# A change to a kernel

A Trainium2 kernel in raw Bass. Each change is traced through the code before it is run; then its result is given, and at the end why.

## The inputs

From the reference program:

~~~python
kernel_name = 'mk_gnn_resnorm_d2_gnn_r8_6b9563'
~~~

The reference program's inputs, by name, type and shape:

~~~text
x: float32 [6250, 96]
src: int32 [206250]
dst: int32 [206250]
edge_attr_4: float32 [206250, 4]
L0_gnn_W_node: float32 [96, 96]
L0_gnn_b_node: float32 [96]
L0_gnn_g_node: float32 [96]
L0_gnn_beta_node: float32 [96]
L0_gnn_W_edge: float32 [4, 96]
L0_gnn_b_edge: float32 [96]
L0_gnn_g_edge: float32 [96]
L0_gnn_beta_edge: float32 [96]
L0_gnn_W_msg: float32 [288, 96]
L0_gnn_b_msg: float32 [96]
L0_gnn_g_msg: float32 [96]
L0_gnn_beta_msg: float32 [96]
L1_gnn_W: float32 [3, 96, 96]
L1_gnn_att_src: float32 [3, 4, 24]
L1_gnn_att_dst: float32 [3, 4, 24]
L1_gnn_bias: float32 [3, 96]
~~~

## The kernel

This version passes the check below. Parts that the changes do not touch are left out, as marked.

~~~python
from contextlib import ExitStack
import concourse.bass as bass
from concourse import mybir
ALU = mybir.AluOpType
ACT = mybir.ActivationFunctionType
AX = mybir.AxisListType
F32 = mybir.dt.float32
I32 = mybir.dt.int32
BF16 = mybir.dt.bfloat16
P = 128
N, E, D, DE = 6250, 206250, 96, 4
LAYERS, H = 3, 4
C = D // H
EPS = 1e-5
SLOPE = 0.2
GAIN = 1 / SLOPE - 1
TPG = 7
GE = P * TPG
NG = -(-E // GE)
EPAD = NG * GE
NT = -(-N // P)
NPAD = NT * P
RING = 8
ERING = RING
# ... lines 25 to 28 left out
LEAD_M = 0
WA = 32
NWA = NPAD // WA
SPARE_A = 2
SPARE_M = 2
TW = D + 1 + H
WX = TW + H
MW = D + 1
ROW_A = D + 4
ROW_B = D
TBW = WA + 5
PARTS = [(0, 0), (1, 0), (2, 0), (0, 1), (1, 1), (0, 2)]
KE = len(PARTS) * DE
KD = KE + 2
# ... lines 43 to 54 left out
LISTW = 64
AT_A, AT_M = 0, 4 * len(QUADS_A)
TOP = 2 * (NWA + SPARE_A) * ROW_A
BACK, STEPS_AT = 4, 6
PAIRS = NG * NWA // 2 + 2
LIST = -(-PAIRS // P) * P
CH = 512
FULL = E // CH
SPAN = 8
SURE = 4
KG = -(-NG // P)
MASKED = -1e30
# ... lines 67 to 73 stand in the diff
            return ctx.enter_context(nc.sbuf_tensor(name, shape, dt))
        def dram(name, shape, dt=F32):
            return nc.dram_tensor(name, shape, dt).ap()
        names = []
        def sem(name):
            names.append(name)
            return ctx.enter_context(nc.semaphore(name))
        table_m = dram("table_m", (NPAD, D))
        table_a = dram("table_a", (NPAD, TW))
        steps = dram("steps", (LIST, LISTW), I32)
        b_dram = dram("b_dram", (3, NPAD, D), BF16)
        edge_parts = dram("edge_parts", (KD, EPAD), BF16)
        iota = sb("iota", [P, 2 * P])
        part = sb("part", [P, 1])
        part_i = sb("part_i", [P, 4], I32)
        ident = sb("ident", [P, P])
        ones = sb("ones", [P, P])
        dstf = sb("dstf", [P, (NG + 1) * TPG])
        ctl = sb("ctl", [1, 8], I32)
# ... lines 93 to 96 left out
        rows = sb("rows", [P, RING, TPG, TW])
        XT = sb("XT", [D + 1, NPAD])
        xn = sb("xn", [P, NT, D])
        big = sb("big", [P, (NWA + SPARE_A) * ROW_A])
        w_all = sb("w_all", [D + 1, LAYERS, WX])
        bias_all = sb("bias_all", [D, LAYERS])
        w_l = sb("w_l", [D + 1, WX])
        bias_l = sb("bias_l", [D, 1])
        small = sb("small", [P, 64])
        rowsb = sb("rowsb", [P, 8, D])
        work = sb("work", [P, 8008])
        lnst = sb("lnst", [P, NT, 6])
        lnmv = sb("lnmv", [P, NT, 2])
        lnr = sb("lnr", [P, NT])
# ... lines 111 to 117 stand in the diff
        s_a = sem("s_a")
        s_p = sem("s_p")
        s_q = sem("s_q")
        wt = dict(
            Wn=sb("sWn", [D, D]), W1=sb("sW1", [D, D]), W2=sb("sW2", [D, D]), W3=sb("sW3", [D, D]),
 cols=sb("cols", [D, 8]),
            We6=sb("sWe6", [KE, D]), We_b=sb("sWe_b", [KE, D], BF16),
            WT=sb("sWT", [D, LAYERS, D]), att=sb("att", [D, LAYERS, 2 * H]),
        )
        cols = wt["cols"]
        W3s = sb("W3s", [D + 1, D])
# ... lines 129 to 135 stand in the diff
                dve.wait_ge(counted, 2 * k + 1)
                if k < 2:
                    dve.tensor_tensor(v, v, p, ALU.subtract).then_inc(counted, 1)
                    dve.wait_ge(counted, 2 * k + 2)
        def column(v):
# ... lines 141 to 147 stand in the diff
        s_split = sem("s_split")
        s_parts = sem("s_parts")
        s_dst = sem("s_dst")
        s_digit = sem("s_digit")
        DSEG = EPAD // P
        dst_c, dst_d = (rows[:].rearrange("p r j c -> p (r j c)")[:, k * DSEG:(k + 1) * DSEG].bitcast(I32) for k in range(2))
# ... lines 154 to 196 stand in the diff
                          allow_small_or_imprecise_dtypes=True).then_inc(s_iota, 1)
# ... lines 198 to 207 stand in the diff
                dve.wait_ge(s_const, 1)
                dve.memset(w_all[D:D + 1, :, D:D + 1], 1.0)
# ... lines 210 to 214 left out
                dve.tensor_scalar(small[:, 6:7], part[:], float(KE + 1), None, ALU.is_equal).then_inc(s_const, 1)
                dve.wait_ge(s_const, 2)
# ... lines 217 to 226 left out
                dve.tensor_tensor(small[:, 2:3], small[:, 2:3], small[:, 6:7], ALU.add).then_inc(s_const, 1)
                dve.wait_ge(s_const, 4)
                dve.scalar_tensor_tensor(select[:, :, 0:WA], select[:, :, 0:WA], float(WA), n_of, ALU.mult, ALU.add)
# ... lines 230 to 235 stand in the diff
                        dve.wait_ge(s_digit, 2)
# ... lines 237 to 278 stand in the diff
                    n += 1
                    ins.then_inc(s_d, 1)
                    dve.wait_ge(s_d, n)
                view = dstf[:, TPG:].rearrange("p (g j) -> p g j", j=TPG)
                dve.tensor_reduce(gmm[:, 0, :], view, AX.X, ALU.min)
                dve.tensor_reduce(gmm[:, 1, :], view, AX.X, ALU.max).then_inc(s_red, 1)
# ... lines 285 to 291 left out
                last_group = dstf[:, NG * TPG:(NG + 1) * TPG]
                link(dve.scalar_tensor_tensor(last_group, small[:, 24:24 + TPG], PADDED, last_group, ALU.mult, ALU.add))
# ... lines 294 to 301 stand in the diff
                link(dve.tensor_copy(lo_hi[:, KG:], lo_hi_i[:, KG:]))
                link(dve.tensor_scalar(lo_hi[:, KG:], lo_hi[:, KG:], 1.0, None, ALU.add))
                link(dve.scalar_tensor_tensor(lo_hi[:, 0:KG], lo_hi[:, KG:], float(WA), lo_hi[:, 0:KG], ALU.mult, ALU.add))
                for k in range(KG):
                    dve.tensor_scalar(spread[:, k, 0, :], ones[:], lo_hi[:, KG + k:KG + k + 1], None, ALU.mult)
# ... lines 307 to 314 stand in the diff
                dve.wait_ge(s_ends, 2)
                link(dve.tensor_scalar(small[0:1, 25:26], small[0:1, 24:25], 3.0, None, ALU.add))
                link(dve.tensor_scalar(small[0:1, 24:25], small[0:1, 24:25], 1.0 - 2 * SURE, None, ALU.add))
                link(dve.tensor_copy(ctl[0:1, 6:8], small[0:1, 24:26]))
                dve.tensor_scalar(ctl[0:1, 0:1], ctl[0:1, 6:7], 1, None, ALU.arith_shift_right)
                link(dve.tensor_scalar(ctl[0:1, 5:6], ctl[0:1, 7:8], 8, None, ALU.arith_shift_right))
# ... lines 321 to 348 stand in the diff
                    return v.unsqueeze(1).broadcast_to([P, STEPS_AT, NG])
                chunks = dve.value_load(ctl[0:1, 1:2], min_val=1, max_val=LIST // P)
                with dve.Fori(0, chunks) as c:
                    n = 0
                    def link(ins):
                        nonlocal n
                        n += 1
                        ins.then_inc(s_l, 1)
                        dve.wait_ge(s_l, OPS * c + n)
                    OPS = 15
                    link(dve.tensor_tensor(hit, over_steps(endv[:, 0, :]), over_groups(of["q"]), ALU.is_le))
                    link(dve.tensor_reduce(of["group"], hit, AX.X, ALU.add))
                    link(dve.tensor_tensor(hit, over_steps(iota[:, 0:NG]), over_groups(of["group"]), ALU.is_equal))
                    link(dve.tensor_tensor(hit, hit, over_steps(endv[:, 1, :]), ALU.mult))
                    link(dve.tensor_reduce(of["base"], hit, AX.X, ALU.add))
                    link(dve.scalar_tensor_tensor(of["base"], of["q"], float(WA), of["base"], ALU.mult, ALU.add))
                    dve.tensor_scalar(of["group"], of["group"], float(NG - 1), None, ALU.min)
                    link(dve.tensor_scalar(of["base"], of["base"], float(NPAD), 0.0, ALU.min, ALU.max))
                    dve.tensor_copy(int_of["group"], of["group"])
                    link(dve.tensor_copy(int_of["base"], of["base"]))
                    dve.tensor_scalar(int_of["ring"], int_of["group"], RING - 1, None, ALU.bitwise_and)
                    dve.tensor_scalar(int_of["window"], int_of["base"], 5, None, ALU.arith_shift_right)
                    link(dve.tensor_scalar(int_of["table"], int_of["base"], WA - 1, None, ALU.bitwise_and))
                    for f, of_int in (("window", "window"), ("table", "table"), ("shift", "table")):
                        dve.tensor_copy(of[f], int_of[of_int])
                    dve.tensor_copy(of["node"], of["base"])
                    link(dve.tensor_copy(of["slot"], int_of["ring"]))
                    dve.tensor_scalar(of["eslot"], of["slot"], float(GE), None, ALU.mult)
                    dve.tensor_scalar(of["ready"], of["group"], 1.0, float(TPG), ALU.add, ALU.mult)
                    dve.tensor_scalar(of["row"], of["window"], float(ROW_A), None, ALU.mult)
                    link(dve.tensor_scalar(of["parts"], of["window"], float(ROW_B), None, ALU.mult))
                    dve.tensor_scalar(of["slot"], of["slot"], float(TPG * TW), None, ALU.mult)
                    link(dve.tensor_scalar(of["table"], of["table"], float(TBW), None, ALU.mult))
# ... lines 382 to 386 left out
                    link(dve.tensor_copy(got_i, got))
                    dve.sem_inc(s_rec, 1)
# ... lines 389 to 475 stand in the diff
        e_in = work[0:KE, 0:SPAN * CH].bitcast(BF16).rearrange("p (b n) -> p b n", b=2)
        relu_u = work[0:D, 4704:4704 + 4 * CH].rearrange("p (b n) -> p b n", b=4)
        estat = big[0:D, 0:(FULL + 1) * 6].rearrange("p (n s) -> p n s", s=6)
        s_ein = [sem(f"s_ein{b}") for b in range(2)]
        s_u = sem("s_u")
# ... lines 481 to 484 left out
        s_nodes = sem("s_nodes")
        lift_n = sb("lift_n", [D, D + 1])
# ... lines 487 to 507 stand in the diff
                def chunk(b, j, k, n=CH):
                    pe.matmul(bank(k % 4, D, n), wt["We_b"][:], e_in[:, b, j * CH:j * CH + n],
                              start=True, stop=True).then_inc(s_u, 1)
                for b in range(2):
                    pe.wait_ge(s_ein[b], 16)
# ... lines 513 to 533 left out
            def _(act):
                def chunk(k, n=CH):
                    nc.scalar.activation(relu_u[:, k % 4, 0:n], bank(k % 4, D, n), ACT.Relu,
                                         bias=cols[:, 3:4]).then_inc(s_ru, 1)
# ... lines 538 to 545 left out
                with act.Fori(1, FULL // 8) as i:
                    for j in range(8):
                        act.wait_ge(s_u, 8 * i + j + 1)
                        act.wait_ge(s_st, 8 * i + (j - 3))
                        chunk(j)
                for k in range(FULL // 8 * 8, FULL + 1):
                    act.wait_ge(s_u, k + 1)
                    act.wait_ge(s_st, k - 3)
                    chunk(k, CH if k < FULL else TAIL)
                act.wait_ge(s_ew, 3)
# ... lines 556 to 561 stand in the diff
                last.then_inc(s_nodes, 1)
                dve.wait_ge(s_nodes, 1)
                dve.bn_aggr(small[0:D, 42:44], lnst[0:D, 0:NB, :].rearrange("p n s -> p (n s)")).then_inc(s_nodes, 1)
                dve.wait_ge(s_nodes, 2)
                dve.tensor_scalar(small[0:D, 43:44], small[0:D, 43:44], EPS, None, ALU.add).then_inc(s_nodes, 1)
# ... lines 567 to 569 left out
                dve.tensor_tensor(small[0:D, 43:44], small[0:D, 43:44], cols[:, 1:2], ALU.mult).then_inc(s_nodes, 1)
# ... lines 571 to 592 left out
                dve.tensor_scalar(W3s[0:D, :], wt["W3"][:], small[0:D, 39:40], None, ALU.mult)
# ... lines 594 to 710 left out
                def _(dve):
                    emit.vector_first(dve)
                    take_pairs(dve, emit.vector_quads, emit.vector(dve))
                @block.scalar
                def _(act):
                    act.preload_act_table(ACT.Exp)
                    take_pairs(act, emit.scalar_quads, emit.scalar(act))
                @block.tensor
                def _(pe):
                    emit.tensor_first(pe)
                    take_pairs(pe, emit.tensor_quads, emit.tensor(pe))
# ... lines 722 to 789 left out
                    dve.tensor_scalar(b_low, b_all[:, bass.ds(at("parts", 0) + ROW_B, D)],
                                      selects[0:3 * WA, bass.ds(at("table", 0) + WA + 1, 1)], None, ALU.mult).then_inc(s["low_ready"], 1)
                    dve.wait_ge(s["low_ready"], q + 1)
                    dve.scalar_tensor_tensor(b_win[:, par], b_all[:, bass.ds(at("parts", 0), D)],
                                             selects[0:3 * WA, bass.ds(at("table", 0) + WA, 1)], b_low,
                                             ALU.mult, ALU.add).then_inc(s["win_ready"], 1)
                def match(q, par, at):
                    d = dstf[:, bass.ds(at("ready", 0), TPG)]
                    dve.scalar_tensor_tensor(eq[:, par], d.unsqueeze(2).broadcast_to([P, TPG, WA]), base_w[:, bass.ds(at("window", 0), 1)],
                                             iota[:, bass.ds(at("shift", 0), WA)].unsqueeze(1).broadcast_to([P, TPG, WA]),
                                             ALU.subtract, ALU.is_equal).then_inc(s["eq_ready"], 1)
# ... lines 801 to 895 left out
            def _(pool):
                pool.memset(acc_m, 0.0)
            @block.vector
            def _(dve):
                dve.memset(rr[:, :, :, D:MW], 1.0)
                dve.memset(square_sums, 0.0)
                dve.memset(uT[D:D + 1], 1.0)
                dve.memset(b_stack[:, NWA:, :], 0.0)
# ... lines 904 to 921 left out
        locmax, alone, shift = (small[:, 48 + 2 * k:50 + 2 * k] for k in range(3))
        neg, fall, keep, both = (small[:, 8 + 4 * k:12 + 4 * k].rearrange("p (s k) -> p s k", s=2) for k in range(4))
# ... lines 924 to 961 left out
                    dve.scalar_tensor_tensor(ne, d, big[:, bass.ds(at("row", 0) + BASE, 1)],
                                             selects[:, bass.ds(at("table", 0), WA)].unsqueeze(1).broadcast_to([P, TPG, WA]),
                                             ALU.subtract, ALU.not_equal).then_inc(s["ne_ready"], 1)
# ... lines 965 to 1081 left out
        CHUNKED = 3
        chunks = [list(range(b, min(NB, b + CHUNKED))) for b in range(0, NB, CHUNKED)]
# ... lines 1084 to 1196 left out
                def link(ins):
                    nonlocal n
                    n += 1
                    ins.then_inc(s_d3, 1)
                    dve.wait_ge(s_d3, n)
# ... lines 1202 to 1253 left out
            def _(pool):
                for v in cleared:
                    pool.sem_clear(v)
                pool.memset(big[:, STACK_AT:], 0.0).then_inc(s_zero, 1)
                pool.wait_ge(s_sums, NB)
                pool.memset(big[:, 0:STACK_AT], 0.0).then_inc(s_zero, 1)
                pool.wait_ge(s_zero, 2)
                pool.iota(acc[:, :, BASE], [[WA, NWA + SPARE_A]], base=0, channel_multiplier=0,
                          allow_small_or_imprecise_dtypes=True).then_inc(s_zero, 1)
            @block.sync
            def _(sp):
                for c in range(NCH):
                    t0, t1 = span(c)
                    sp.wait_ge(s_first, chunks[c][-1] + 1)
                    sp.dma_start(table_rows[:, t0:t1, :], stage[:, t0:t1, 0:TW]).then_inc(s_first_table, 16)
                sp.wait_ge(s_first_table, 16 * NCH)
        b_sems = {n: sem(n) for n in ("s_weights", "s_rden", "s_fold", "s_fold_pool", "s_turn", "s_x", "s_product", "s_stage", "s_table")}
        Attention.cleared_within = tuple(b_sems.values())
        with nc.Fori(0, LAYERS - 1) as l:
            edge_block(QUADS_A, AT_A, table_a, TW, False, Attention, l + 1)
            with nc.Block() as block:
                @block.gpsimd
                def _(pool):
                    pool.wait_ge(b_sems["s_rden"], 3)
                    for c in range(NCH):
                        fold(pool, c, (QUARTERS - 1,)).then_inc(b_sems["s_fold_pool"], 1)
                    for v in (*cleared, *a_sems.values()):
                        pool.sem_clear(v)
# ... lines 1282 to 1302 left out
                def _(dve):
                    divisors(dve, b_sems["s_rden"])
                    dve.memset(acc[:, :, NEGMAX], FLOOR)
                    for c in range(NCH + 2):
                        if c < NCH:
                            fold(dve, c, range(QUARTERS - 1)).then_inc(b_sems["s_fold"], 1)
                        if c >= 2:
                            dve.wait_ge(b_sems["s_stage"], chunks[c - 2][-1] + 1)
                            logits(dve, c - 2)
                @block.tensor
                def _(pe):
                    def turn(b):
# ... lines 1315 to 1318 left out
                        ts = tiles[b]
# ... lines 1320 to 1332 left out
                def _(sp):
                    for c in range(NCH):
                        t0, t1 = span(c)
                        sp.wait_ge(b_sems["s_stage"], chunks[c][-1] + 1)
                        sp.dma_start(table_rows[:, t0:t1, :], stage[:, t0:t1, 0:TW]).then_inc(b_sems["s_table"], 16)
                    sp.wait_ge(b_sems["s_table"], 16 * NCH)
# ... lines 1339 to 1351 left out
        with nc.Block() as block:
            @block.tensor
            def _(pe):
                pe.matmul(ps[:, 0, 0:D], ones[0:1, :], rowsb[0:1, 1, :], start=True, stop=True).then_inc(s_row, 1)
            @block.gpsimd
            def _(pool):
                pool.wait_ge(s_row, 2)
                for c in range(NCH):
                    t0, t1 = span(c)
                    v = folded[:, t0:t1, :]
                    pool.wait_ge(s_last, c + 1)
                    pool.tensor_tensor(v, v, rowsb[:, 6, :].unsqueeze(1).broadcast_to([P, t1 - t0, D]), ALU.add).then_inc(s_biased, 1)
                    pool.wait_ge(s_biased, 2 * c + 1)
                    pool.tensor_scalar(v, v, 0.0, None, ALU.max).then_inc(s_biased, 1)
                    pool.wait_ge(s_biased, 2 * c + 2)
                    pool.tensor_tensor(xn[:, t0:t1, :], xn[:, t0:t1, :], v, ALU.add).then_inc(s_res, 1)
            @block.scalar
            def _(act):
                nc.scalar.activation(rowsb[:, 7, 0:1], ones[:, 0:1], ACT.Sqrt)
                for c in range(NCH):
                    t0, t1 = span(c)
                    act.wait_ge(s_var5, c + 1)
                    nc.scalar.activation(lnr[:, t0:t1], lnr[:, t0:t1], ACT.Sqrt).then_inc(s_root5, 1)
                    act.wait_ge(s_scaled5, c + 1)
                    for t in range(t0, t1):
                        last = nc.scalar.activation(xn[:, t, :], xn[:, t, :], ACT.Identity, bias=lnshift[:, t:t + 1], scale=lnr[:, t:t + 1])
                    last.then_inc(s_fin, 1)
# ... lines 1379 to 1381 left out
                def link(ins):
                    nonlocal n
                    n += 1
                    ins.then_inc(s_d5, 1)
                    dve.wait_ge(s_d5, n)
# ... lines 1387 to 1412 left out
            def _(sp):
                for c in range(NCH):
                    t0, t1 = span(c)
                    whole = min(t1, NT - 1)
                    sp.wait_ge(s_fin, c + 1)
                    if whole > t0:
                        sp.dma_start(out[t0 * P:whole * P, :].rearrange("(t p) c -> p t c", p=P), xn[:, t0:whole, :]).then_inc(s_out, 16)
                    if t1 == NT:
                        sp.dma_start(out[(NT - 1) * P:N, :], xn[0:N - (NT - 1) * P, NT - 1, :]).then_inc(s_out, 16)
                sp.wait_ge(s_out, 16 * OUTS)
_RENAME = dict(
    Wn="L0_gnn_W_node", bn="L0_gnn_b_node", gn="L0_gnn_g_node", betan="L0_gnn_beta_node",
# ... lines 1425 to 1431 stand in the diff
    import concourse.bacc as _bacc
    from concourse import mybir as _mybir
    from concourse.bass_utils import run_bass_kernel_spmd as _run
    given = {k: _np.ascontiguousarray(inputs[v]) for k, v in _RENAME.items()}
    x = _np.ascontiguousarray(inputs["x"])
    given["x"] = x
    given["xT"] = _np.concatenate([x.T, _np.zeros((D, NPAD - N), x.dtype)], axis=1)
    source, target = _np.asarray(inputs["src"]), _np.asarray(inputs["dst"])
# ... lines 1440 to 1445 stand in the diff
    nc = _bacc.Bacc("TRN2", target_bir_lowering=False, num_devices=1)
    arrays, args = {}, []
# ... lines 1448 to 1455 left out
~~~

## The check

Each version is built for the chip and then run in the instruction-level simulator with its race detector on. The run must end, and the outputs must be finite and agree with the reference within bounds. A version can fail by a data race, a semaphore race, a deadlock, NaN or inf, wrong values, a read of memory that it has not written, or a refusal by the build. The simulator fills memory that was never written with NaN and refuses most reads of bytes that still belong to an earlier tile. The race detector takes semaphore waits and drains, with what follows from them, as order. Queue order serves between TensorE's matmuls and transposes, except in the row-tile case below; on another engine it does not order a compute instruction's write after an earlier compute instruction's read, whatever the distance. It also counts as data races, when nothing orders them, two engines on one PSUM bank and 32-partition quadrant, reads included; two matmuls from different row tiles of one tiling mode into one bank and quadrant; and two Pool instructions in which different Q7 cores both read or both write the same 16 partitions, the cores being counted from each operand's start partition. A wait on an engine's compute instruction covers its earlier compute instructions. Most reads of SBUF or PSUM bytes last written under another tensor's name are refused, padding included.

## Change 1, to the kernel above

~~~diff
--- before.py
+++ after.py
@@ -67,7 +67,7 @@
 FLOOR = 1e20
 PENALTY = 3e30
 PADDED = 1e9
-def gnn_kernel(nc, x, xT, src, dst, edgeT, Wn, bn, gn, betan, We, be, ge, betae,
+def gnn_kernel(nc, x, xT, src, dst, dstg, edgeT, Wn, bn, gn, betan, We, be, ge, betae,
                Wm, bm, gm, betam, Wl, WlT, att_src, att_dst, bias, out):
     with ExitStack() as ctx:
         def sb(name, shape, dt=F32):
@@ -111,7 +111,8 @@
         ps = ctx.enter_context(nc.psum_tensor("ps", [P, 8, 512], F32))
         def bank(b, rows_, cols):
             return ps[0:rows_, b, 0:cols]
-        s_load = sem("s_load")
+        s_e, s_dsti, s_we, s_cols, s_xw, s_late, s_ctl, s_xmem, s_xin = (
+            sem(n) for n in ("s_e", "s_dsti", "s_we", "s_cols", "s_xw", "s_late", "s_ctl", "s_xmem", "s_xin"))
         s_iota = sem("s_iota")
         s_const = sem("s_const")
         s_v = sem("s_v")
@@ -129,7 +130,6 @@
         pick = sb("pick", [KD, D], BF16)
         node_fix = sb("node_fix", [D + 1, D])
         sum_fix = sb("sum_fix", [D + 1, D])
-        LOADS = 13 + 2 * H
         def split(dve, counted, v, parts):
             for k, p in enumerate(parts):
                 dve.tensor_copy(p, v).then_inc(counted, 1)
@@ -141,7 +141,6 @@
             return v.rearrange("(c o) -> c o", o=1)
         def row(v):
             return v.rearrange("(o c) -> o c", o=1)
-        LOADED = 16 * (13 + 6 + 2 + 1 + 2 * H + len(PARTS))
         SEG = EPAD * DE // P
         e_all = big[:, 2432:2432 + SEG]
         e_part = [big[:, 9488 + k * SEG // 2:9488 + (k + 1) * SEG // 2].bitcast(BF16) for k in range(3)]
@@ -154,43 +153,84 @@
         digits = [big[:, k * (DSEG + 1) // 2:(k + 1) * (DSEG + 1) // 2].bitcast(BF16)[:, 0:DSEG] for k in range(2)]
         def edge_view(v):
             return v.rearrange("c (a n) -> (c a) n", n=SEG)
+        lo_hi = small[:, 8:8 + 2 * KG]
+        lo_hi_i = sb("lohi", [P, 2 * KG], I32)
+        gmm = work[:, 2048:2048 + 2 * NG].rearrange("p (k g) -> p k g", k=2)
+        tri = work[:, 2560:2560 + KG * NG].rearrange("p (k g) -> p k g", k=KG)
+        eye = work[:, 3072:3072 + KG * NG].rearrange("p (k g) -> p k g", k=KG)
+        spread = work[:, 3584:3584 + KG * 2 * P].rearrange("p (k v m) -> p k v m", k=KG, v=2)
+        endv = work[:, 4608:4608 + 2 * NG].rearrange("p (v g) -> p v g", v=2)
+        hit = work[:, 6400:6400 + STEPS_AT * NG].rearrange("p (s g) -> p s g", s=STEPS_AT)
+        got = work[:, 6144:6144 + LISTW]
+        got_i = work[:, 6144 + LISTW:6144 + 2 * LISTW].bitcast(I32)
+        FIELDS = ("q", "group", "base", "ready", "slot", "eslot", "row", "table", "window", "parts", "shift", "node")
+        of = {f: work[:, 5120 + 8 * k:5120 + 8 * k + STEPS_AT] for k, f in enumerate(FIELDS)}
+        INTS = ("group", "ring", "base", "window", "table")
+        int_of = {f: work[:, 5632 + 8 * k:5632 + 8 * k + STEPS_AT].bitcast(I32) for k, f in enumerate(INTS)}
+        s_red, s_tr, s_mm, s_ends, s_rec, s_sent, s_d, s_l = (
+            sem(n) for n in ("s_red", "s_tr", "s_mm", "s_ends", "s_rec", "s_sent", "s_d", "s_l"))
+        sizes = [min(P, NG - k * P) for k in range(KG)]
+        nfT = XT[0:D, :]
+        acc_m = big[0:MW, 0:NPAD + WA]
+        STACK_AT = NPAD + WA
+        EDGES_AT = STACK_AT + (NWA + SPARE_A) * ROW_B // 2
+        b_all = big[0:3 * WA, STACK_AT:EDGES_AT].bitcast(BF16)
+        b_stack = b_all.rearrange("p (w c) -> p w c", c=ROW_B)
+        stage_m = rows[:].rearrange("p r j c -> p (r j c)")[:, 0:NT * D].rearrange("p (t c) -> p t c", c=D)
+        b_rows = xn[:].rearrange("p t c -> p (t c)").rearrange("p (t c) -> p t c", c=D)
+        b_part = [v.bitcast(BF16).rearrange("p (t c) -> p t c", c=D) for v in (
+            big[:, 2432:2432 + NT * D // 2], big[:, 4784:4784 + NT * D // 2], big[:, 7136:7136 + NT * D // 2])]
+        lift = sb("lift", [D, D + 1])
+        s_c1 = sem("s_c1")
+        s_t1 = sem("s_t1")
+        s_t2 = sem("s_t2")
+        s_tab = sem("s_tab")
+        s_w = sem("s_w")
+        s_n = sem("s_n")
+        s_nf = sem("s_nf")
+        s_bsplit = sem("s_bsplit")
+        s_sent_b = sem("s_sent_b")
+        s_stack = sem("s_stack")
+        TB = 4
+        NB = -(-NT // TB)
+        tiles = [list(range(b * TB, min(NT, b * TB + TB))) for b in range(NB)]
+        def load(eng, to, of, counted):
+            eng.dma_start(to, of).then_inc(counted, 16)
+        spare_w = work[0:KE, 1700:1700 + D]
         with nc.Block() as block:
             @block.sync
             def _(sp):
                 dsti = work[:, 0:NG * TPG].bitcast(I32)
+                load(sp, e_all, edge_view(edgeT), s_e)
+                load(sp, dsti, dstg, s_dsti)
+                load(sp, dst_c, dst.rearrange("(p n) -> p n", p=P), s_dst)
                 with nc.allow_non_contiguous_dma(reason="columns of channels"):
-                    sp.dma_start(dst_c, dst.rearrange("(p n) -> p n", p=P)).then_inc(s_dst, 16)
-                    sp.dma_start(dsti.rearrange("p (g j) -> p g j", j=TPG),
-                                 dst.rearrange("(g p j) -> p g j", p=P, j=TPG)).then_inc(s_load, 16)
-                    sp.dma_start(XT[0:D, :], xT).then_inc(s_load, 16)
-                    sp.dma_start(xn[:, 0:NT - 1, :], x[0:(NT - 1) * P, :].rearrange("(t p) c -> p t c", p=P)).then_inc(s_load, 16)
-                    sp.dma_start(wt["Wn"][:], Wn).then_inc(s_load, 16)
-                    for k in range(3):
-                        sp.dma_start(wt[f"W{k + 1}"][:], Wm[k * D:(k + 1) * D, :]).then_inc(s_load, 16)
                     for k in range(len(PARTS)):
-                        sp.dma_start(wt["We6"][k * DE:(k + 1) * DE, :], We).then_inc(s_load, 16)
-                    sp.dma_start(e_all, edge_view(edgeT)).then_inc(s_load, 16)
-                    sp.dma_start(wt["WT"][:], WlT.rearrange("l o i -> o l i")).then_inc(s_load, 16)
-                    sp.dma_start(bias_all[:], bias.rearrange("l c -> c l")).then_inc(s_load, 16)
-                    sp.dma_start(rowsb[D:D + 1, 0, :], row(bm)).then_inc(s_load, 16)
-                    sp.dma_start(rowsb[0:1, 1, :], bias[LAYERS - 1:LAYERS, :]).then_inc(s_load, 16)
+                        load(sp, wt["We6"][k * DE:(k + 1) * DE, :], We, s_we)
                     for k, v in enumerate((bn, gn, betan, be, ge, betae, gm, betam)):
-                        sp.dma_start(cols[:, k:k + 1], column(v)).then_inc(s_load, 16)
-                    sp.wait_ge(s_const, 1)
-                    sp.dma_start(w_all[0:D, :, 0:D], Wl.rearrange("l i o -> i l o")).then_inc(s_load, 16)
-                    sp.dma_start(xn[0:N - (NT - 1) * P, NT - 1, :], x[(NT - 1) * P:N, :]).then_inc(s_load, 16)
-                    for h in range(H):
-                        for k, v in enumerate((att_src, att_dst)):
-                            sp.dma_start(wt["att"][h * C:(h + 1) * C, :, k * H + h:k * H + h + 1],
-                                         v[:, h, :].rearrange("l (c o) -> c l o", o=1)).then_inc(s_load, 16)
-                for k in range(2):
-                    sp.wait_ge(s_digit, 2 * k + 2)
-                    sp.dma_start(edge_parts[KE + k:KE + k + 1, :].rearrange("c (p n) -> (c p) n", p=P), digits[k]).then_inc(s_parts, 16)
+                        load(sp, cols[:, k:k + 1], column(v), s_cols)
+                    load(sp, bias_all[:], bias.rearrange("l c -> c l"), s_cols)
+                    load(sp, rowsb[D:D + 1, 0, :], row(bm), s_cols)
+                    load(sp, rowsb[0:1, 1, :], bias[LAYERS - 1:LAYERS, :], s_cols)
                 for e in range(3):
                     sp.wait_ge(s_split, 1 + 2 * e)
                     for k, (of_e, _) in enumerate(PARTS):
                         if of_e == e:
                             sp.dma_start(edge_view(edge_parts[k * DE:(k + 1) * DE, :]), e_part[e]).then_inc(s_parts, 16)
+                for k in range(2):
+                    sp.wait_ge(s_digit, 2 * k + 2)
+                    sp.dma_start(edge_parts[KE + k:KE + k + 1, :].rearrange("c (p n) -> (c p) n", p=P), digits[k]).then_inc(s_parts, 16)
+                sp.wait_ge(s_t2, NB)
+                sp.dma_start(table_m.rearrange("(t p) c -> p t c", p=P), stage_m).then_inc(s_tab, 16)
+                sp.wait_ge(s_ctl, 1)
+                chunks = sp.value_load(ctl[0:1, 1:2], min_val=1, max_val=LIST // P)
+                with sp.Fori(0, chunks) as c:
+                    sp.wait_ge(s_rec, c + 1)
+                    sp.dma_start(steps[bass.ds(c * P, P), :], got_i).then_inc(s_sent, 16)
+                sp.wait_ge(s_sent, 16)
+                for k in range(3):
+                    sp.wait_ge(s_bsplit, 1 + 2 * k)
+                    sp.dma_start(b_dram[k].rearrange("(t p) c -> p t c", p=P), b_part[k]).then_inc(s_sent_b, 16)
             @block.gpsimd
             def _(pool):
                 pool.iota(iota[:], [[1, 2 * P]], base=0, channel_multiplier=0,
@@ -198,10 +238,80 @@
                 pool.iota(part[:], [[0, 1]], base=0, channel_multiplier=1,
                           allow_small_or_imprecise_dtypes=True).then_inc(s_iota, 1)
                 pool.iota(part_i[:, 0:1], [[0, 1]], base=0, channel_multiplier=1).then_inc(s_iota, 1)
+            @block.scalar
+            def _(act):
+                load(act, XT[0:D, :], xT, s_xw)
+                for k in range(2):
+                    load(act, wt[f"W{k + 1}"][:], Wm[k * D:(k + 1) * D, :], s_xw)
+                load(act, wt["Wn"][:], Wn, s_late)
+                load(act, wt["W3"][:], Wm[2 * D:3 * D, :], s_late)
+                with nc.allow_non_contiguous_dma(reason="columns of channels"):
+                    load(act, wt["WT"][:], WlT.rearrange("l o i -> o l i"), s_late)
+                    act.wait_ge(s_const, 1)
+                    load(act, w_all[0:D, :, 0:D], Wl.rearrange("l i o -> i l o"), s_late)
+                    for h in range(H):
+                        for k, v in enumerate((att_src, att_dst)):
+                            load(act, wt["att"][h * C:(h + 1) * C, :, k * H + h:k * H + h + 1],
+                                 v[:, h, :].rearrange("l (c o) -> c l o", o=1), s_late)
+                act.wait_ge(s_digit, 4)
+                for k in range(2):
+                    for b, ts in enumerate(tiles):
+                        act.wait_ge(s_t1, k * NB + b + 1)
+                        to = stage_m if k == 0 else b_rows
+                        nc.scalar.activation(to[:, ts[0]:ts[-1] + 1, :],
+                                             ps[:, (k * NB + b) % 2, 0:len(ts) * D].rearrange("p (t c) -> p t c", c=D),
+                                             ACT.Copy).then_inc(s_t2, 1)
+                act.wait_ge(s_cols, 16 * 11)
+                for b in range(NB):
+                    n = min(512, NPAD - b * 512)
+                    act.wait_ge(s_n, b + 1)
+                    nc.scalar.activation(nfT[:, b * 512:b * 512 + n], bank(2 + b % 2, D, n), ACT.Relu,
+                                         bias=cols[:, 0:1]).then_inc(s_nf, 1)
+            @block.tensor
+            def _(pe):
+                pe.wait_ge(s_xw, 16 * 3)
+                def product_of(k, b):
+                    if k * NB + b >= 2:
+                        pe.wait_ge(s_t2, k * NB + b - 1)
+                    ts = tiles[b]
+                    for t in ts:
+                        last = pe.matmul(ps[:, (k * NB + b) % 2, (t - ts[0]) * D:(t - ts[0] + 1) * D],
+                                         XT[0:D, t * P:(t + 1) * P], wt[f"W{k + 1}"][:], start=True, stop=True)
+                    last.then_inc(s_t1, 1)
+                for b in range(NB):
+                    product_of(0, b)
+                pe.wait_ge(s_red, 1)
+                for k in range(KG):
+                    for v in range(2):
+                        last = pe.transpose(ps[0:sizes[k], 4 + k, v * P:(v + 1) * P],
+                                            gmm[:, v, k * P:k * P + sizes[k]], ident[:])
+                last.then_inc(s_tr, 1)
+                for b in range(NB // 2):
+                    product_of(1, b)
+                pe.wait_ge(s_red, 2)
+                for k in range(KG):
+                    m = sizes[k]
+                    pe.matmul(bank(6, P, NG), spread[0:m, k, 0, :], tri[0:m, k, :], start=(k == 0), stop=(k == KG - 1))
+                for k in range(KG):
+                    m = sizes[k]
+                    last = pe.matmul(bank(7, P, NG), spread[0:m, k, 1, :], eye[0:m, k, :], start=(k == 0), stop=(k == KG - 1))
+                last.then_inc(s_mm, 1)
+                for b in range(NB // 2, NB):
+                    product_of(1, b)
+                pe.wait_ge(s_late, 16 * (4 + 2 * H))
+                for l in range(LAYERS):
+                    last = pe.matmul(ps[0:D, 7, 256 + l * 2 * H:256 + (l + 1) * 2 * H], wt["WT"][:, l, :], wt["att"][:, l, :],
+                                     start=True, stop=True)
+                last.then_inc(s_w, 1)
+                for b in range(NB):
+                    n = min(512, NPAD - b * 512)
+                    if b >= 2:
+                        pe.wait_ge(s_nf, b - 1)
+                    pe.matmul(bank(2 + b % 2, D, n), wt["Wn"][:], XT[0:D, b * 512:b * 512 + n],
+                              start=True, stop=True).then_inc(s_n, 1)
             @block.vector
             def _(dve):
                 dve.memset(wt["att"][:], 0.0)
-                dve.memset(xn[:, NT - 1, :], 0.0)
                 dve.memset(XT[D:D + 1, :], 1.0)
                 dve.memset(w_all[:], 0.0)
                 dve.memset(ones[:], 1.0).then_inc(s_const, 1)
@@ -230,6 +340,9 @@
                 dve.tensor_scalar(select[:, :, WA + 4], select[:, :, WA + 4], small[:, 1:2], None, ALU.add)
                 dve.tensor_scalar(pick[:], ones[0:KD, 0:D], small[0:KD, 2:3], None, ALU.mult).then_inc(s_const, 1)
                 dve.wait_ge(s_const, 5)
+                dve.memset(lift[:], 0.0)
+                dve.wait_ge(s_e, 16)
+                split(dve, s_split, e_all, e_part)
                 dve.wait_ge(s_dst, 16)
                 for k, (of_digit, by, op) in enumerate(zip(digits, (DIGIT, (1 << DIGIT) - 1), (ALU.arith_shift_right, ALU.bitwise_and))):
                     if k:
@@ -237,42 +350,9 @@
                     dve.tensor_scalar(dst_d, dst_c, by, None, op).then_inc(s_digit, 1)
                     dve.wait_ge(s_digit, 2 * k + 1)
                     dve.tensor_copy(of_digit, dst_d).then_inc(s_digit, 1)
-                dve.wait_ge(s_load, LOADED)
+                dve.wait_ge(s_dsti, 16)
                 dve.tensor_copy(dstf[:, TPG:], work[:, 0:NG * TPG].bitcast(I32)).then_inc(s_const, 1)
                 dve.wait_ge(s_const, 6)
-                split(dve, s_split, e_all, e_part)
-                we, spare = wt["We6"][:], work[0:KE, 2048:2048 + D]
-                n = 6
-                for v in (1, 2):
-                    first = DE * min(k for k, (_, w) in enumerate(PARTS) if w == v)
-                    for ins in (lambda: dve.tensor_copy(wt["We_b"][:], we),
-                                lambda: dve.tensor_scalar(small[0:KE, 2 + v:3 + v], part[0:KE, :], float(first), None, ALU.is_ge),
-                                lambda: dve.tensor_scalar(spare, wt["We_b"][:], small[0:KE, 2 + v:3 + v], None, ALU.mult),
-                                lambda: dve.tensor_tensor(we, we, spare, ALU.subtract)):
-                        ins().then_inc(s_const, 1)
-                        n += 1
-                        dve.wait_ge(s_const, n)
-                dve.tensor_copy(wt["We_b"][:], we)
-        lo_hi = small[:, 8:8 + 2 * KG]
-        lo_hi_i = sb("lohi", [P, 2 * KG], I32)
-        gmm = work[:, 2048:2048 + 2 * NG].rearrange("p (k g) -> p k g", k=2)
-        tri = work[:, 2560:2560 + KG * NG].rearrange("p (k g) -> p k g", k=KG)
-        eye = work[:, 3072:3072 + KG * NG].rearrange("p (k g) -> p k g", k=KG)
-        spread = work[:, 3584:3584 + KG * 2 * P].rearrange("p (k v m) -> p k v m", k=KG, v=2)
-        endv = work[:, 4608:4608 + 2 * NG].rearrange("p (v g) -> p v g", v=2)
-        hit = work[:, 6400:6400 + STEPS_AT * NG].rearrange("p (s g) -> p s g", s=STEPS_AT)
-        got = work[:, 6144:6144 + LISTW]
-        got_i = work[:, 6144 + LISTW:6144 + 2 * LISTW].bitcast(I32)
-        FIELDS = ("q", "group", "base", "ready", "slot", "eslot", "row", "table", "window", "parts", "shift", "node")
-        of = {f: work[:, 5120 + 8 * k:5120 + 8 * k + STEPS_AT] for k, f in enumerate(FIELDS)}
-        INTS = ("group", "ring", "base", "window", "table")
-        int_of = {f: work[:, 5632 + 8 * k:5632 + 8 * k + STEPS_AT].bitcast(I32) for k, f in enumerate(INTS)}
-        s_red, s_tr, s_mm, s_ends, s_rec, s_sent, s_d, s_l = (
-            sem(n) for n in ("s_red", "s_tr", "s_mm", "s_ends", "s_rec", "s_sent", "s_d", "s_l"))
-        sizes = [min(P, NG - k * P) for k in range(KG)]
-        with nc.Block() as block:
-            @block.vector
-            def _(dve):
                 n = 0
                 def link(ins):
                     nonlocal n
@@ -294,8 +374,8 @@
                 dve.wait_ge(s_tr, 1)
                 for k in range(KG):
                     m = sizes[k]
-                    dve.tensor_reduce(lo_hi[0:m, k:k + 1], ps[0:m, k, 0:P], AX.X, ALU.min)
-                    link(dve.tensor_reduce(lo_hi[0:m, KG + k:KG + k + 1], ps[0:m, k, P:2 * P], AX.X, ALU.max))
+                    dve.tensor_reduce(lo_hi[0:m, k:k + 1], ps[0:m, 4 + k, 0:P], AX.X, ALU.min)
+                    link(dve.tensor_reduce(lo_hi[0:m, KG + k:KG + k + 1], ps[0:m, 4 + k, P:2 * P], AX.X, ALU.max))
                 link(dve.tensor_tensor(lo_hi[:, KG:], lo_hi[:, KG:], lo_hi[:, 0:KG], ALU.subtract))
                 link(dve.tensor_copy(lo_hi_i[:, KG:], lo_hi[:, KG:]))
                 link(dve.tensor_scalar(lo_hi_i[:, KG:], lo_hi_i[:, KG:], 5, None, ALU.arith_shift_right))
@@ -307,8 +387,8 @@
                     last = dve.tensor_scalar(spread[:, k, 1, :], ones[:], lo_hi[:, k:k + 1], None, ALU.mult)
                 last.then_inc(s_red, 1)
                 dve.wait_ge(s_mm, 1)
-                link(dve.tensor_copy(endv[:, 0, :], ps[:, 2, 0:NG]))
-                link(dve.scalar_tensor_tensor(endv[:, 1, :], endv[:, 0, :], float(-WA), ps[:, 3, 0:NG], ALU.mult, ALU.add))
+                link(dve.tensor_copy(endv[:, 0, :], ps[:, 6, 0:NG]))
+                link(dve.scalar_tensor_tensor(endv[:, 1, :], endv[:, 0, :], float(-WA), ps[:, 7, 0:NG], ALU.mult, ALU.add))
                 dve.tensor_copy(ends[:], endv[0:1, 0, :]).then_inc(s_ends, 1)
                 dve.wait_ge(s_ends, 1)
                 dve.tensor_copy(small[0:1, 24:25], ends[0:1, NG - 1:NG]).then_inc(s_ends, 1)
@@ -321,28 +401,19 @@
                 link(dve.tensor_copy(small[0:1, 25:26], ctl[0:1, 5:6]))
                 link(dve.tensor_scalar(small[0:1, 25:26], small[0:1, 25:26], 1.0, None, ALU.add))
                 link(dve.tensor_copy(ctl[0:1, 1:2], small[0:1, 25:26]))
+                dve.sem_inc(s_ctl, 1)
                 link(dve.tensor_scalar(small[:, 26:27], part[:], 2.0, float(-BACK), ALU.mult, ALU.add))
                 link(dve.tensor_scalar(of["q"], iota[:, 0:STEPS_AT], small[:, 26:27], None, ALU.add))
                 link(dve.memset(got, 0.0))
-            @block.tensor
-            def _(pe):
-                pe.wait_ge(s_red, 1)
-                for k in range(KG):
-                    for v in range(2):
-                        last = pe.transpose(ps[0:sizes[k], k, v * P:(v + 1) * P],
-                                            gmm[:, v, k * P:k * P + sizes[k]], ident[:])
-                last.then_inc(s_tr, 1)
-                pe.wait_ge(s_red, 2)
-                for k in range(KG):
-                    m = sizes[k]
-                    pe.matmul(bank(2, P, NG), spread[0:m, k, 0, :], tri[0:m, k, :], start=(k == 0), stop=(k == KG - 1))
-                for k in range(KG):
-                    m = sizes[k]
-                    last = pe.matmul(bank(3, P, NG), spread[0:m, k, 1, :], eye[0:m, k, :], start=(k == 0), stop=(k == KG - 1))
-                last.then_inc(s_mm, 1)
-        with nc.Block() as block:
-            @block.vector
-            def _(dve):
+                dve.wait_ge(s_we, 16 * len(PARTS))
+                we = wt["We6"][:]
+                for v in (1, 2):
+                    lead = DE * min(k for k, (_, w) in enumerate(PARTS) if w == v)
+                    link(dve.tensor_copy(wt["We_b"][:], we))
+                    link(dve.tensor_scalar(small[0:KE, 2 + v:3 + v], part[0:KE, :], float(lead), None, ALU.is_ge))
+                    link(dve.tensor_scalar(spare_w, wt["We_b"][:], small[0:KE, 2 + v:3 + v], None, ALU.mult))
+                    link(dve.tensor_tensor(we, we, spare_w, ALU.subtract))
+                dve.tensor_copy(wt["We_b"][:], we)
                 def over_groups(v):
                     return v.unsqueeze(2).broadcast_to([P, STEPS_AT, NG])
                 def over_steps(v):
@@ -389,87 +460,12 @@
                     link(dve.tensor_scalar(of["q"], of["q"], float(2 * P), None, ALU.add))
                     assert n == OPS
                     dve.wait_ge(s_sent, 16 * c + 16)
-            @block.sync
-            def _(sp):
-                chunks = sp.value_load(ctl[0:1, 1:2], min_val=1, max_val=LIST // P)
-                with sp.Fori(0, chunks) as c:
-                    sp.wait_ge(s_rec, c + 1)
-                    sp.dma_start(steps[bass.ds(c * P, P), :], got_i).then_inc(s_sent, 16)
-                sp.wait_ge(s_sent, 16)
-        nfT = XT[0:D, :]
-        acc_m = big[0:MW, 0:NPAD + WA]
-        STACK_AT = NPAD + WA
-        EDGES_AT = STACK_AT + (NWA + SPARE_A) * ROW_B // 2
-        b_all = big[0:3 * WA, STACK_AT:EDGES_AT].bitcast(BF16)
-        b_stack = b_all.rearrange("p (w c) -> p w c", c=ROW_B)
-        stage_m = rows[:].rearrange("p r j c -> p (r j c)")[:, 0:NT * D].rearrange("p (t c) -> p t c", c=D)
-        b_rows = work[:, 0:NT * D].rearrange("p (t c) -> p t c", c=D)
-        b_part = [v.bitcast(BF16).rearrange("p (t c) -> p t c", c=D) for v in (
-            big[:, 2432:2432 + NT * D // 2], big[:, 4784:4784 + NT * D // 2], big[:, 7136:7136 + NT * D // 2])]
-        lift = sb("lift", [D, D + 1])
-        s_c1 = sem("s_c1")
-        s_t1 = sem("s_t1")
-        s_t2 = sem("s_t2")
-        s_tab = sem("s_tab")
-        s_w = sem("s_w")
-        s_n = sem("s_n")
-        s_nf = sem("s_nf")
-        s_bsplit = sem("s_bsplit")
-        s_sent_b = sem("s_sent_b")
-        s_stack = sem("s_stack")
-        TB = 4
-        NB = -(-NT // TB)
-        tiles = [list(range(b * TB, min(NT, b * TB + TB))) for b in range(NB)]
-        with nc.Block() as block:
-            @block.tensor
-            def _(pe):
-                for l in range(LAYERS):
-                    last = pe.matmul(ps[0:D, 6, l * 2 * H:(l + 1) * 2 * H], wt["WT"][:, l, :], wt["att"][:, l, :],
-                                     start=True, stop=True)
-                last.then_inc(s_w, 1)
-                for k in range(2):
-                    for b, ts in enumerate(tiles):
-                        if k * NB + b >= 2:
-                            pe.wait_ge(s_t2, k * NB + b - 1)
-                        for t in ts:
-                            last = pe.matmul(ps[:, (k * NB + b) % 2, (t - ts[0]) * D:(t - ts[0] + 1) * D],
-                                             XT[0:D, t * P:(t + 1) * P], wt[f"W{k + 1}"][:], start=True, stop=True)
-                        last.then_inc(s_t1, 1)
-                for b in range(NB):
-                    n = min(512, NPAD - b * 512)
-                    if b >= 4:
-                        pe.wait_ge(s_nf, b - 3)
-                    pe.matmul(bank(2 + b % 4, D, n), wt["Wn"][:], XT[0:D, b * 512:b * 512 + n],
-                              start=True, stop=True).then_inc(s_n, 1)
-            @block.vector
-            def _(dve):
-                dve.memset(lift[:], 0.0)
+                dve.wait_ge(s_t2, 2 * NB)
+                split(dve, s_bsplit, b_rows, b_part)
                 dve.wait_ge(s_w, 1)
-                got_w = ps[0:D, 6, 0:LAYERS * 2 * H].rearrange("p (l k h) -> p l k h", l=LAYERS, k=2)
+                got_w = ps[0:D, 7, 256:256 + LAYERS * 2 * H].rearrange("p (l k h) -> p l k h", l=LAYERS, k=2)
                 dve.tensor_copy(w_all[0:D, :, D + 1:TW], got_w[:, :, 0, :])
                 dve.tensor_copy(w_all[0:D, :, TW:WX], got_w[:, :, 1, :])
-                for k in range(2):
-                    for b, ts in enumerate(tiles):
-                        dve.wait_ge(s_t1, k * NB + b + 1)
-                        to = stage_m if k == 0 else b_rows
-                        dve.tensor_copy(to[:, ts[0]:ts[-1] + 1, :],
-                                        ps[:, (k * NB + b) % 2, 0:len(ts) * D].rearrange("p (t c) -> p t c", c=D)).then_inc(s_t2, 1)
-                dve.wait_ge(s_t2, 2 * NB)
-                split(dve, s_bsplit, b_rows, b_part)
-            @block.sync
-            def _(sp):
-                sp.wait_ge(s_t2, NB)
-                sp.dma_start(table_m.rearrange("(t p) c -> p t c", p=P), stage_m).then_inc(s_tab, 16)
-                for k in range(3):
-                    sp.wait_ge(s_bsplit, 1 + 2 * k)
-                    sp.dma_start(b_dram[k].rearrange("(t p) c -> p t c", p=P), b_part[k]).then_inc(s_sent_b, 16)
-            @block.scalar
-            def _(act):
-                for b in range(NB):
-                    n = min(512, NPAD - b * 512)
-                    act.wait_ge(s_n, b + 1)
-                    nc.scalar.activation(nfT[:, b * 512:b * 512 + n], bank(2 + b % 4, D, n), ACT.Relu,
-                                         bias=cols[:, 0:1]).then_inc(s_nf, 1)
         TAIL = E - FULL * CH
         MACRO = FULL // SPAN
         REST = FULL - MACRO * SPAN
@@ -487,21 +483,32 @@
         with nc.Block() as block:
             @block.sync
             def _(sp):
+                def load_chunks(i, b):
+                    if not (isinstance(i, int) and i == 0):
+                        sp.wait_ge(s_u, 2 * SPAN * i - SPAN + SPAN * b)
+                    sp.dma_start(e_in[:, b, :],
+                                 edge_parts[0:KE, bass.ds(i * (2 * SPAN * CH) + b * SPAN * CH, SPAN * CH)]).then_inc(s_ein[b], 16)
+                def load_stack(k):
+                    sp.wait_ge(s_sent_b, 16 * 3)
+                    sp.dma_start(b_stack[k * WA:(k + 1) * WA, 0:NWA, :], b_dram[k].rearrange("(w n) c -> n w c", n=WA)).then_inc(s_stack, 16)
+                def load_x():
+                    sp.wait_ge(s_xmem, 1)
+                    sp.dma_start(xn[:, 0:NT - 1, :], x[0:(NT - 1) * P, :].rearrange("(t p) c -> p t c", p=P)).then_inc(s_xin, 16)
+                    sp.dma_start(xn[0:N - (NT - 1) * P, NT - 1, :], x[(NT - 1) * P:N, :]).then_inc(s_xin, 16)
                 sp.wait_ge(s_parts, 16 * (len(PARTS) + 2))
-                sp.wait_ge(s_sent_b, 16 * 3)
-                for k in range(3):
-                    sp.dma_start(b_stack[k * WA:(k + 1) * WA, 0:NWA, :], b_dram[k].rearrange("(w n) c -> n w c", n=WA)).then_inc(s_stack, 16)
-                for b in range(2):
-                    sp.dma_start(e_in[:, b, :], edge_parts[0:KE, b * SPAN * CH:(b + 1) * SPAN * CH]).then_inc(s_ein[b], 16)
-                with sp.Fori(1, MACRO // 2) as i:
+                between = [lambda: load_stack(0), lambda: load_stack(1), lambda: load_stack(2), load_x]
+                for i in range(len(between)):
                     for b in range(2):
-                        sp.wait_ge(s_u, 2 * SPAN * i - SPAN + SPAN * b)
-                        sp.dma_start(e_in[:, b, :],
-                                     edge_parts[0:KE, bass.ds(i * (2 * SPAN * CH) + b * SPAN * CH, SPAN * CH)]).then_inc(s_ein[b], 16)
+                        load_chunks(i, b)
+                    between[i]()
+                with sp.Fori(len(between), MACRO // 2) as i:
+                    for b in range(2):
+                        load_chunks(i, b)
                 sp.wait_ge(s_u, MACRO * SPAN)
                 rest = E - MACRO * SPAN * CH
                 sp.dma_start(e_in[:, 0, 0:rest], edge_parts[0:KE, MACRO * SPAN * CH:E]).then_inc(s_ein[0], 16)
                 sp.wait_ge(s_stack, 16 * 3)
+                sp.wait_ge(s_xin, 16 * 2)
                 sp.wait_ge(s_tab, 16)
             @block.tensor
             def _(pe):
@@ -556,6 +563,7 @@
                 nc.scalar.activation(small[0:D, 32:34], small[0:D, 34:36], ACT.Sqrt).then_inc(s_sq, 1)
             @block.vector
             def _(dve):
+                dve.memset(xn[:, NT - 1, :], 0.0).then_inc(s_xmem, 1)
                 for b in range(NB):
                     m = min(512, N - b * 512)
                     last = dve.bn_stats(lnst[0:D, b, :], nfT[:, b * 512:b * 512 + m])
@@ -1425,7 +1433,7 @@
     We="L0_gnn_W_edge", be="L0_gnn_b_edge", ge="L0_gnn_g_edge", betae="L0_gnn_beta_edge",
     Wm="L0_gnn_W_msg", bm="L0_gnn_b_msg", gm="L0_gnn_g_msg", betam="L0_gnn_beta_msg",
     Wl="L1_gnn_W", att_src="L1_gnn_att_src", att_dst="L1_gnn_att_dst", bias="L1_gnn_bias")
-_ORDER = ["x", "xT", "src", "dst", "edgeT", "Wn", "bn", "gn", "betan", "We", "be", "ge", "betae",
+_ORDER = ["x", "xT", "src", "dst", "dstg", "edgeT", "Wn", "bn", "gn", "betan", "We", "be", "ge", "betae",
           "Wm", "bm", "gm", "betam", "Wl", "WlT", "att_src", "att_dst", "bias"]
 def kernel(**inputs):
     import numpy as _np
@@ -1440,6 +1448,7 @@
     source = _np.concatenate([source, _np.zeros(NC * CHUNK * GE - E, source.dtype)])
     given["src"] = source.reshape(NC * CHUNK, P, TPG).transpose(1, 0, 2).reshape(P, NC * IW)
     given["dst"] = _np.concatenate([target, _np.full(EPAD - E, NPAD - 1, target.dtype)])
+    given["dstg"] = given["dst"].reshape(NG, P, TPG).transpose(1, 0, 2).reshape(P, NG * TPG)
     attr = _np.asarray(inputs["edge_attr_4"])
     given["edgeT"] = _np.concatenate([attr.T, _np.zeros((DE, EPAD - E), attr.dtype)], axis=1)
     given["WlT"] = _np.ascontiguousarray(_np.transpose(given["Wl"], (0, 2, 1)))
~~~

### Trace

1. The diff in order.
 - Signature: adds `dstg`; host side adds `_ORDER` and `given["dstg"]`.
 - Semaphores: `s_load` is replaced by `s_e`, `s_dsti`, `s_we`, `s_cols`, `s_xw`, `s_late`, `s_ctl`, `s_xmem`, `s_xin`; `LOADS` and `LOADED` go.
 - Views are hoisted; `b_rows` moves from `work` to `xn`; `spare_w` is new in `work`.
 - Three blocks become one: sync reorders its loads and takes over table, steps and `b_dram` stores; scalar issues loads, evacuates products, does nfT.
 - Tensor: products in banks 0/1, transposes in 4/5, sums in 6/7, attention weights in 7 at column 256, nodes in 2/3.
 - Vector: edge split first, new PSUM banks, `s_ctl`, We split by `link`, then `b_rows` split.
 - Edge block: stack and x loads interleave with chunk loads; xn tail memset moves there.

2. Numbers. NG = 231, EPAD = 206976, NT = 49, NPAD = 6272, KG = 2 with sizes 128 and 103, NB = 13, SEG = 6468, DSEG = 1617, KE = 24, MACRO = 50.

3. Load counts. `s_xw`: XT, W1, W2 give 48, and `pe.wait_ge(s_xw, 16 * 3)` matches. `s_late`: Wn, W3, WT, Wl and 8 att pieces give 12, the same as 4 + 2H. `s_cols`: 8 columns and 3 more give 11. `s_we`: 6. Each wait asks for the full total, so the partial increments of several DMAs cannot satisfy it early.

4. Do the att and `w_all` DMAs collide with the Vector memsets? `act.wait_ge(s_const, 1)` comes first, and that increment sits on the `ones` memset, after the `att` and `w_all` memsets. A wait on an engine's compute instruction covers its earlier compute instructions. XT's DMA takes rows 0 to 95 and the memset row 96: disjoint.

5. Does `stage_m` overwrite dst data? `dst_c` is rows 0:1617, `dst_d` 1617:3234, `stage_m` 0:4704. `act.wait_ge(s_digit, 4)` precedes the evacuations, and the fourth increment follows the last read of `dst_d`. Ordered.

6. big. `e_all` is 2432:8900, `e_part` 9488:19190, digits 0:1618, `b_part` 2432:9488. `b_part` overlays only `e_all`, whose users are the DMA waited through `s_e` and the Vector split, whose own increments are waited on. Vector writes `b_part` much later, after further waits on its own completions. The `e_part` stores are untouched.

7. work. dsti 0:1617, `spare_w` 1700:1796, gmm 2048:2510, tri to 3022, eye to 3534, spread to 4096, endv 4608:5070, hit 6400:7786. Disjoint; moving `b_rows` out to xn is what makes this fit. All of xn's 49 tiles are written by ACT at k = 1 before `dve.wait_ge(s_t2, 2 * NB)` lets the split read.

8. Can the merged block deadlock? PE `product_of(0, b)` needs s_t2 up to 11, given by ACT once s_digit reaches 4, which needs Pool's iotas and sync's early loads. PE then needs `s_red` 1 from Vector, which depends on s_dsti and s_const. Vector waits `s_tr`, then `s_mm`; in between PE runs products 13 to 18 and waits for ACT only. Sync waits s_split, s_digit, `s_t2 >= 13`, then `s_ctl`, incremented before Vector's list loop. In the loop Vector waits s_sent, which sync supplies. No cycle is found.

9. Banks 0/1: product index 2 waits `s_t2 >= 1`, index 25 waits `s_t2 >= 24`, so ACT has read the bank two trips back. Banks 2/3: b = 2 waits `s_nf >= 1`, b = 12 waits 11. Banks 4/5 are written once and then read after `s_tr`. These are ordered.

10. Bank 7. PE writes `bank(7, P, NG)`, columns 0 to 230, and increments `s_mm`. Vector then does `dve.wait_ge(s_mm, 1)`, copies bank 6, and reads `ps[:, 7, 0:NG]` in the `scalar_tensor_tensor` into `endv[:, 1, :]`, all 128 partitions. PE later writes `ps[0:D, 7, 256 + l * 2 * H:...]`, partitions 0 to 95 of the same bank. The columns are disjoint, but the bank and quadrants 0 to 2 are shared. Which wait holds PE until Vector's read is done?

11. PE's instructions between `last.then_inc(s_mm, 1)` and the weight matmuls are products k = 1, b = 6..12, waiting s_t2 = 18 up to 24, and `pe.wait_ge(s_late, 192)`. s_t2 is incremented only by ACT, whose waits up to then are `s_const` 1, `s_digit` 4 and s_t1. s_late comes from DMAs issued by ACT after `s_const` 1. Vector posts `s_digit` 4 and `s_const` 1 long before it waits on s_mm. So no chain leads from the bank 7 read back to PE. `s_red` 2 is also before the read. Vector's next signals, `s_ends`, `s_ctl` and link's `s_d`, are waited on by neither PE nor ACT.

12. Did the old code order it? Formerly the weights went to bank 6 in a later `nc.Block()`, after the block that read banks 2 and 3. The merge removed that boundary and put both uses in bank 7. The Trainium skill's PSUM page says two engines on one bank and quadrant collide even at disjoint columns, and advises guarding by bank and quadrant. The check counts an unordered pair of this kind as a data race.

13. Does the delay of seven product trips help? It may separate the two in time, but for this pair the detector takes only semaphore waits and drains, with what follows from them, as order, so the pair stays unordered. The reverse direction, Vector's `got_w` read, is covered by `s_w`.

14. The rest. The edge block's `load_chunks` waits 8, 16, 24, 32... on s_u for i >= 1, the reader of the same buffer each time. `load_x` waits `s_xmem`. b_stack occupies big 6304:15808, and sync first waits s_parts in full and `s_sent_b` 48, so its bytes are free; estat stays below 2418. `link` is redefined with n = 0 in the list loop only after its s_d uses. No other fault is seen.

15. Weighing. Load counts, overlays and waits close. The unordered pair on bank 7, Vector's read of the window bases against PE's attention-weight matmuls, holds on every schedule as far as ordering goes, and it precedes any output. The forecast is a data race on PSUM bank 7.

Verdict before the run: it fails with a data race (chance of passing: 6 in 100).

### Result

The version failed with a data race.

~~~text
PsumBankConflict: PSUM bank conflict (core 0): PE WRITE(ps) and the earlier DVE READ(ps) both use PSUM bank 7, partitions 0-31, and nothing orders them: the earlier instruction is DVE instruction #61 and engine PE is only synchronized with DVE instructions through #59.
Prior Instruction I-486 : DVE TensorScalarPtr wait:S[s_d]>=17 out=[dt.float32@work_set+4839:[[8008, 128], [1, 231]]] in=[dt.float32@work_set+4608:[[8008, 128], [1, 231]], -32, dt.float32@ps_set+3584:[[4096, 128], [1, 231]]] op0=AluOpType.mult reverse0=False op1=AluOpType.add reverse1=False apply_transpose=False is_tensor_scalar_addr=False is_scalar_tensor_tensor=True is_tensor_tensor_scan=False negate_second_output=False  update:S[s_d]++1
Current Instruction I-360 :  PE Matmult wait:S[s_late]>=192 out=[dt.float32@ps_set+3840:[[4096, 96], [1, 8]]] in=[dt.float32@att_set:[[24, 96], [1, 8]], dt.float32@sWT_set:[[288, 96], [1, 96]]] start_tensor_calc=True stop_tensor_calc=True tile_size=(128, 128) tile_position=(0, 0) 
~~~

## Trying a fix

Step 10 found this fault, and steps 11 to 13 confirmed it: I-486, DVE instruction #61, is the read of `ps[:, 7, 0:NG]`; I-360 is the first attention-weight matmul, which waits only on `s_late` 192. PE's knowledge stops at #59, the `s_red` 2 instruction. PE needs a wait on a Vector increment posted after #61; the first is `s_ends` 1.

~~~diff
--- before.py
+++ after.py
@@ -300,4 +300,5 @@
                     product_of(1, b)
                 pe.wait_ge(s_late, 16 * (4 + 2 * H))
+                pe.wait_ge(s_ends, 1)
                 for l in range(LAYERS):
                     last = pe.matmul(ps[0:D, 7, 256 + l * 2 * H:256 + (l + 1) * 2 * H], wt["WT"][:, l, :], wt["att"][:, l, :],
~~~

The first `s_ends` increment sits on the copy into `ends`, issued after the bank 7 read and its `link` wait, so PE's wait covers that read. The second increment follows Vector's wait on the first, so the count is safe. Vector needs only `s_mm`, already posted, to get there, so no cycle arises. The columns and `got_w` stay as they are. What remains is a second fault hidden behind this one, in the merged block or the edge block; none was found. Chance of passing: 85 in 100.

The patched version passed the check.

The run confirms the order that the new wait supplies, and shows no second fault; the patched version was not run on a chip. The patch cures the fault with one wait. An increment posted after #61 is not the only choice: the read itself raises `s_d` to 18 through `link`, and a wait by PE for that count would order it too. It gives up a start of the weight matmuls before the copy into `ends`. Bank 5 at column 256 would be another place: Vector's reads there precede the second `s_red` increment, which PE already awaits; this was not run.

## Why change 1 failed

The deciding rule is the check's: two engines on one PSUM bank and 32-partition quadrant need an order between them that follows from semaphore waits or drains, disjoint columns or not. The PSUM page of the Trainium skill states the same hazard. Before the change, the weights went to bank 6 in a block after the one that read the sums from banks 2 and 3, so the two shared no bank.

On a chip an overlap would raise `PSUM_COLLISION` and mostly return wrong data to the reader. Seven product trips make overlap unlikely but order nothing; not run.

The trace in hindsight. Steps 10 and 11 decided it: they name the two accesses and follow the waits of PE and ACT in between back to Vector signals posted before the read. Step 13 rightly refuses elapsed time as order.

Three side remarks are inexact. Step 1 says three blocks become one, but the diff deletes three `with nc.Block() as block:` lines and folds those blocks into the first, so four become one. Step 8 says that PE between `s_tr` and `s_mm` waits for ACT only, but it also does `pe.wait_ge(s_red, 2)`; Vector posts that before its wait on `s_mm`, so no cycle follows. Step 11 says that `s_late` comes from DMAs issued after `s_const` 1, but ACT issues those of Wn, W3 and WT before that wait; they wait on no Vector signal at all, so no chain from the read appears. None of the three touches the verdict.

The recounts hold: 12 loads give 192, products 19 to 25 wait for `s_t2` 18 to 24, and `b_stack` spans 6304:15808. The patched version's pass, with one wait added on PE, settles for the simulator the questions about overlays, deadlock and the edge block in steps 4 to 9 and 14.

To carry over. When blocks are merged or PSUM banks are reassigned, list every engine's last access to each reused bank and quadrant, and find the chain of semaphore waits or drains from it to the next access by another engine, read or write; disjoint columns and intervening work give no order.
